# A change to a kernel

A Trainium2 kernel in Tile. Each change is traced through the code before it is run; then its result is given, and at the end why.

## The inputs

From the reference program:

~~~python
kernel_name = 'mk_gnn_resnorm_d2_gnn_r8_f751b6'
~~~

The reference program's inputs, by name, type and shape:

~~~text
x: float32 [6250, 128]
src: int32 [200000]
dst: int32 [200000]
edge_attr_128: float32 [200000, 128]
L0_gnn_Wq: float32 [8, 128, 16]
L0_gnn_Wk: float32 [8, 128, 16]
L0_gnn_Wv: float32 [8, 128, 16]
L0_gnn_Wke: float32 [8, 128, 16]
L0_gnn_Wve: float32 [8, 128, 16]
L0_gnn_gq: float32 [8, 16]
L0_gnn_bq: float32 [8, 16]
L0_gnn_gk: float32 [8, 16]
L0_gnn_bk: float32 [8, 16]
L0_gnn_gv: float32 [8, 16]
L0_gnn_bv: float32 [8, 16]
L0_gnn_gke: float32 [8, 16]
L0_gnn_bke: float32 [8, 16]
L0_gnn_gve: float32 [8, 16]
L0_gnn_bve: float32 [8, 16]
L0_gnn_relk_W: float32 [32, 16]
L0_gnn_relk_b: float32 [16]
L0_gnn_relk_g: float32 [16]
L0_gnn_relk_beta: float32 [16]
L0_gnn_relv_W: float32 [32, 16]
L0_gnn_relv_b: float32 [16]
L0_gnn_relv_g: float32 [16]
L0_gnn_relv_beta: float32 [16]
L0_gnn_z_W: float32 [16, 16]
L0_gnn_z_b: float32 [16]
L0_gnn_z_g: float32 [16]
L0_gnn_z_beta: float32 [16]
L1_gnn_W1: float32 [128, 128]
L1_gnn_b1: float32 [128]
L1_gnn_W2: float32 [128, 128]
L1_gnn_b2: float32 [128]
L1_gnn_W3: float32 [128, 128]
L1_gnn_b3: float32 [128]
~~~

## The kernel

This version passes the check below. Parts that the changes do not touch are left out, as marked.

~~~python
from contextlib import ExitStack
import numpy as np
import concourse.bass as bass
import concourse.tile as tile
from concourse import mybir
from concourse.bass import ds
FT = mybir.dt.float32
BF = mybir.dt.bfloat16
F16 = mybir.dt.float16
I32 = mybir.dt.int32
AF = mybir.ActivationFunctionType
OP = mybir.AluOpType
AX = mybir.AxisListType
PSUM = bass.MemoryType.PSUM
DRAM = bass.MemoryType.DRAM
N, E, H = 6250, 200000, 8
NTL = 49
NP = NTL * 128
NR = 6400
G, T = 56, 28
GE = G and T * 128
EP = G * GE
# ... lines 23 to 27 left out
class Gnn:
    def __init__(self, ctx, tc, et, xt, x, srcg, dstg, dstr, dstj, dstf, ds0, dge, srcf, wt, vec, blk, rows, wl, cst, out):
        self.ctx, self.tc, self.nc = ctx, tc, tc.nc
        self.et, self.xt, self.x, self.srcg, self.dstg = et, xt, x, srcg, dstg
        self.dstr, self.dstj, self.dstf, self.srcf = dstr, dstj, dstf, srcf
        self.ds0, self.dge = ds0, dge
        self.wt, self.vec, self.blk, self.rows, self.wl, self.cst, self.out = wt, vec, blk, rows, wl, cst, out
        self.run()
    def dram(self, name, shape, dt):
        return self.dpool.tile(shape, dt, name=name)
    def run(self):
        ctx, tc, nc = self.ctx, self.tc, self.nc
        self.dpool = ctx.enter_context(tc.tile_pool(name="dram", bufs=1, space=DRAM))
        self.cp = ctx.enter_context(tc.tile_pool(name="cp", bufs=1))
        self.TAB = self.dram("TAB", [NP, 240], FT)
        self.Q3 = self.dram("Q3", [NR, 384], BF)
        self.AGG = self.dram("AGG", [NR, 128], FT)
        self.NID = self.dram("NID", [NP, 1], I32)
# ... lines 46 to 53 stand in the diff
                self.fp = c.enter_context(tc.tile_pool(name="fastc", bufs=1))
                self.fast_l0()
                self.build_a()
                self.fast_l1()
        with cmp.Else():
            with ExitStack() as c:
                self.sp = c.enter_context(tc.tile_pool(name="slowc", bufs=1))
                self.slow_l0()
                self.slow_l1()
    def consts(self):
        nc, cp = self.nc, self.cp
        cst = cp.tile([128, 376], FT, name="cst")
        nc.sync.dma_start(cst, self.cst)
        self.HB, self.PM, self.ident = cst[:, 0:120], cst[:, 120:248], cst[:, 248:376]
        self.bm8 = cp.tile([128, 8], FT, name="bm8")
        nc.vector.tensor_reduce(self.bm8, cst[:, 248:376].rearrange("p (h d) -> p h d", d=16), axis=AX.X, op=OP.add)
        self.vc = cp.tile([128, len(VEC)], FT, name="vc")
        nc.scalar.dma_start(self.vc, self.vec)
        self.eps = cp.tile([128, 1], FT, name="eps")
        nc.vector.memset(self.eps, EPS)
        self.pidx_i = cp.tile([128, 1], I32, name="pidx_i")
        nc.gpsimd.iota(self.pidx_i, pattern=[[0, 1]], base=0, channel_multiplier=1)
        self.pidx = cp.tile([128, 1], FT, name="pidx")
        nc.vector.tensor_copy(self.pidx, self.pidx_i)
        ii = cp.tile([128, 128], I32, name="iota_i")
        nc.gpsimd.iota(ii, pattern=[[1, 128]], base=0, channel_multiplier=0)
        self.iota = cp.tile([128, 128], FT, name="iota")
        nc.vector.tensor_copy(self.iota, ii)
        self.iob = cp.tile([128, 128], BF, name="iob")
        nc.vector.tensor_copy(self.iob, ii)
        self.identb = cp.tile([128, 128], BF, name="identb")
        nc.vector.tensor_copy(self.identb, self.ident)
        nd = self.nd = cp.tile([128, NR // 128], I32, name="nd")
        nc.gpsimd.iota(nd, pattern=[[128, NR // 128]], base=0, channel_multiplier=1)
        nc.sync.dma_start(self.NID.rearrange("(i p) o -> p (i o)", p=128), nd[:, :NTL])
    def exp_ln_table(self):
        nc = self.nc
        i = mybir.InstLoadActFuncSet(name=nc.get_next_instruction_name(), act_func_set_id=6,
                                     engine=mybir.EngineType.Activation)
        nc.scalar.add_instruction(i)
    def col(self, n):
        return self.vc[:, VI[n]:VI[n] + 1]
    def weights(self):
# ... lines 97 to 105 stand in the diff
        self.w123 = cp.tile([128, 3, 128], FT, name="w123")
        nc.sync.dma_start(self.w123, self.wl)
        with tc.tile_pool(name="wp", bufs=1) as wp, tc.tile_pool(name="wps", bufs=2, space=PSUM) as ps:
            wt = wp.tile([128, 5, 128], FT, name="wt_sb")
            nc.sync.dma_start(wt, self.wt)
            blk = wp.tile([128, 5, 128], FT, name="blk_sb")
            nc.scalar.dma_start(blk, self.blk)
            WQ, WK, WV, WKE, WVE = range(5)
            HB, PM = self.HB, self.PM
# ... lines 115 to 120 left out
            mmw(WKE, HB, 120, self.ewu[:, 0:120])
            mmw(WVE, HB, 120, self.ewu[:, 120:240])
            mmw(WQ, HB, 120, self.nwu[:, 0:120])
            mmw(WK, HB, 120, self.nwu[:, 120:240])
            mmw(WV, HB, 120, self.nwu[:, 240:360])
# ... lines 126 to 130 left out
            for yi, g, wi, dst in ((0, "gke", WKE, self.ewt[:, 0:120]), (2, "gve", WVE, self.ewt[:, 120:240]),
                                   (1, "gk", WK, self.nwt[:, 128:248]), (3, "gv", WV, self.nwt[:, 248:368])):
# ... lines 133 to 140 left out
            mmw(WQ, m, 128, self.nwt[:, 0:128])
            def bc(n):
                return self.col(n).to_broadcast([128, 128])
            p = ps.tile([128, 512], FT, name="wpp")
            nc.tensor.matmul(p[:, 0:128], bc("bq"), mq, start=True, stop=True)
            for o, b1, y1, b2, y2, b3 in ((128, "bk", 1, "bke", 0, "kb"), (248, "bv", 3, "bve", 2, "vb")):
                nc.tensor.matmul(p[:, o:o + 120], bc(b1), y[:, y1, :], start=True, stop=False)
                nc.tensor.matmul(p[:, o:o + 120], bc(b2), y[:, y2, :], start=False, stop=False)
                nc.tensor.matmul(p[:, o:o + 120], bc(b3), HB, start=False, stop=True)
            nc.vector.tensor_copy(self.nct, p[:, :368])
# ... lines 151 to 154 left out
    def rsq(self, out, in_, tmp):
        nc = self.nc
        nc.scalar.activation(tmp, in_, AF.Ln, bias=self.eps, scale=1.0 / 16)
        nc.scalar.activation(out, tmp, AF.Exp, scale=-0.5)
    def nodes(self):
        tc, nc = self.tc, self.nc
        B = 7
        with tc.tile_pool(name="np", bufs=2) as wk, tc.tile_pool(name="nps", bufs=2, space=PSUM) as ps:
            zt = wk.tile([128, 384], BF, name="zt")
            nc.vector.memset(zt, 0.0)
            nc.sync.dma_start(self.Q3[NP:NR, :], zt)
            for b in range(NTL // B):
                xb = wk.tile([128, B * 128], FT, name="xb")
                nc.sync.dma_start(xb, self.xt[:, b * B * 128:(b + 1) * B * 128])
                sq = wk.tile([128, B, 360], FT, name="sq")
                for i in range(B):
                    pu = ps.tile([128, 512], FT, name="pu")
                    nc.tensor.matmul(pu[:, :360], xb[:, i * 128:(i + 1) * 128], self.nwu, start=True, stop=True)
                    nc.scalar.activation(sq[:, i, :], pu[:, :360], AF.Square)
                var = wk.tile([128, B * 24], FT, name="var")
                nc.vector.tensor_reduce(var, sq.rearrange("p b (h d) -> p (b h) d", d=15), axis=AX.X, op=OP.add)
                r = wk.tile([128, B, 24], FT, name="r")
                lt = wk.tile([128, B * 24], FT, name="lt")
                self.rsq(r.rearrange("p b h -> p (b h)"), var, lt)
                res = wk.tile([128, B, 368], FT, name="res")
                for i in range(B):
                    pt = ps.tile([128, 512], FT, name="pt")
                    nc.tensor.matmul(pt[:, :368], xb[:, i * 128:(i + 1) * 128], self.nwt, start=True, stop=True)
                    nc.vector.tensor_mul(res[:, i, 0:120].rearrange("p (h d) -> p h d", d=15),
                                         pt[:, 0:120].rearrange("p (h d) -> p h d", d=15),
                                         r[:, i, 0:8].unsqueeze(2).to_broadcast([128, 8, 15]))
                    nc.vector.tensor_mul(res[:, i, 120:128], pt[:, 120:128], r[:, i, 0:8])
                    nc.vector.tensor_mul(res[:, i, 128:368].rearrange("p (h d) -> p h d", d=15),
                                         pt[:, 128:368].rearrange("p (h d) -> p h d", d=15),
                                         r[:, i, 8:24].unsqueeze(2).to_broadcast([128, 16, 15]))
                nc.vector.tensor_add(res, res, self.nct.unsqueeze(1).to_broadcast([128, B, 368]))
                q3 = wk.tile([128, B, 3, 128], BF, name="q3")
                self.split3(wk, [q3[:, :, k, :] for k in range(3)], res[:, :, 0:128], [128, B, 128])
                rows = slice(b * B * 128, (b + 1) * B * 128)
                nc.sync.dma_start(self.TAB[rows, :].rearrange("(b p) f -> p b f", p=128), res[:, :, 128:368])
                nc.sync.dma_start(self.Q3[rows, :].rearrange("(b p) f -> p b f", p=128),
                                  q3.rearrange("p b k f -> p b (k f)"))
# ... lines 197 to 203 left out
    def index(self):
        tc, nc, cp = self.tc, self.nc, self.cp
        NC = NR // 128
        self.OFF = self.dram("OFF", [NR + 128], FT)
        self.OD = self.dram("OD", [NR, 2], FT)
        self.DREL = self.dram("DREL", [G, GE], BF)
        self.bgi = cp.tile([128, G], I32, name="bgi")
        with tc.tile_pool(name="ip", bufs=1) as wk, tc.tile_pool(name="ipr", bufs=3) as wr, \
                tc.tile_pool(name="ips", bufs=1, space=PSUM) as ps:
# ... lines 213 to 229 left out
            jbi = wk.tile([128, NC], I32, name="jbi")
# ... lines 231 to 234 left out
            nc.vector.tensor_scalar(jb, cnt, -1.0, 0.0, op0=OP.add, op1=OP.max)
# ... lines 236 to 238 left out
            for i in range(NC):
                rw = wr.tile([128, 448], I32, name="rw")
                nc.gpsimd.indirect_dma_start(out=rw, out_offset=None, in_=d448,
                                             in_offset=bass.IndirectOffsetOnAxis(ap=jbi[:, i:i + 1], axis=0))
# ... lines 243 to 245 left out
            nc.vector.scalar_tensor_tensor(cnt, jb, 448.0, cnt2, op0=OP.mult, op1=OP.add)
            pT = ps.tile([NC, 128], FT, name="ipT")
            nc.tensor.transpose(pT, cnt, self.ident)
            od = wk.tile([NC, 128, 2], FT, name="od")
            offT = wk.tile([NC, 128], FT, name="offT")
            nc.vector.tensor_copy(offT, pT)
            nc.vector.tensor_copy(od[:, :, 0], pT)
            tail = wk.tile([1, 128], FT, name="tail")
            nc.vector.memset(tail, float(EP))
            nc.sync.dma_start(self.OFF[0:NR].rearrange("(a b) -> a b", b=128), offT)
            nc.sync.dma_start(self.OFF[NR:NR + 128].rearrange("(a b) -> a b", b=128), tail)
            nxt = wk.tile([NC, 128], FT, name="nxt")
            nc.sync.dma_start(nxt, self.OFF[1:NR + 1].rearrange("(a b) -> a b", b=128))
            nc.vector.tensor_sub(od[:, :, 1], nxt, offT)
            dg = wk.tile([NC, 128], FT, name="dgT")
            nc.vector.tensor_copy(dg, od[:, :, 1])
            nc.sync.dma_start(self.DEG.rearrange("(a b) o -> a (b o)", b=128), dg)
            nc.sync.dma_start(self.OD.rearrange("(a b) o -> a (b o)", b=128), od.rearrange("a b o -> a (b o)"))
            dj = wk.tile([G, GE], I32, name="dj")
            nc.scalar.dma_start(dj, self.dstj)
            dr = wk.tile([G, GE], BF, name="drb")
# ... lines 267 to 269 left out
            nc.scalar.dma_start(self.DREL, dr)
            W = EP // 128
            da = wk.tile([128, W], I32, name="da")
            db = wk.tile([128, W], I32, name="db")
            dc = wk.tile([128, W], I32, name="dc")
# ... lines 275 to 280 left out
            nc.vector.tensor_reduce(v[:, 0:1], jf, axis=AX.X, op=OP.max)
            nc.vector.tensor_tensor(jf, da, dc, op=OP.is_equal)
            nc.vector.scalar_tensor_tensor(jg, da, float(N), jf, op0=OP.is_lt, op1=OP.mult)
            nc.vector.tensor_reduce(v[:, 1:2], jg, axis=AX.X, op=OP.max)
            sp = wk.tile([128, G], FT, name="sp")
            nc.vector.tensor_sub(sp, dgf[:, 1, :], dgf[:, 0, :])
            nc.vector.tensor_scalar(sp, sp, -127.0, None, op0=OP.add)
            nc.vector.tensor_reduce(v[:, 2:3], sp, axis=AX.X, op=OP.max)
            nc.vector.tensor_reduce(v[:, 3:4], v[:, 0:3], axis=AX.X, op=OP.max)
            pv = ps.tile([1, 128], FT, name="ipv")
            nc.tensor.transpose(pv, v[:, 3:4], self.ident)
            vm = wk.tile([1, 1], FT, name="vm")
            nc.vector.tensor_reduce(vm, pv, axis=AX.X, op=OP.max)
            nc.vector.tensor_scalar(vm, vm, 0.0, None, op0=OP.is_le)
            fl = cp.tile([1, 1], I32, name="fl")
            nc.vector.tensor_copy(fl, vm)
        return nc.values_load(fl[0:1, 0:1], min_val=0, max_val=1, skip_runtime_bounds_check_because="a comparison's result")
# ... lines 298 to 394 stand in the diff
                nc.gpsimd.indirect_dma_start(out=run, out_offset=None, in_=QF[:, :],
# ... lines 396 to 411 stand in the diff
                nc.vector.tensor_copy(l3[:, 0, :], se)
# ... lines 413 to 455 stand in the diff
        self.A = [self.dram(f"A{c}", [128, NTL, w], F16) for c, (_, w) in enumerate(self.CH)]
        NB = 25
        PAIRS = NP // 2
        with tc.tile_pool(name="ba", bufs=1) as w1, tc.tile_pool(name="bw", bufs=2) as wk, \
                tc.tile_pool(name="bps", bufs=2, space=PSUM) as ps:
            odp = w1.tile([128, NB, 4], FT, name="odp")
            nc.vector.memset(odp, 0.0)
            ov = self.OD.rearrange("(q two) o -> q (two o)", two=2)
            nc.sync.dma_start(odp[:, :24, :], ov[0:3072, :].rearrange("(k p) o -> p k o", p=128))
            nc.sync.dma_start(odp[:64, 24, :], ov[3072:3136, :])
            oi = w1.tile([128, NB, 2], I32, name="oip")
            nc.vector.tensor_copy(oi, odp[:, :, 0:4:2])
            nidp = w1.tile([128, NB, 2], I32, name="nidp")
            nc.gpsimd.iota(nidp, pattern=[[256, NB], [1, 2]], base=0, channel_multiplier=2)
            nidf = w1.tile([128, NB, 2], FT, name="nidf")
            nc.vector.tensor_copy(nidf, nidp)
            par = w1.tile([128, 2], FT, name="par")
            nc.vector.memset(par[:, 0:1], 0.0)
            nc.vector.memset(par[:, 1:2], 49.0)
            lo2 = w1.tile([128, NB * 128, 2], BF, name="lo2")
            hi2 = w1.tile([128, NB * 128, 2], BF, name="hi2")
            io49 = w1.tile([128, 98], BF, name="io49")
# ... lines 478 to 480 left out
            for k0 in range(0, NB, KB):
                sr = wk.tile([128, KB, 2, 64], I32, name="sr")
                for k in range(KB):
                    for q in range(2):
                        nc.gpsimd.indirect_dma_start(out=sr[:, k, q, :], out_offset=None, in_=sf,
                                                     in_offset=bass.IndirectOffsetOnAxis(ap=oi[:, k0 + k, q:q + 1], axis=0))
                sh = [128, KB, 2, 64]
                dg = odp[:, k0:k0 + KB, 1:4:2].unsqueeze(3).to_broadcast(sh)
                it = self.iota[:, :64].unsqueeze(1).unsqueeze(1).to_broadcast(sh)
                m1 = wk.tile(sh, FT, name="m1")
                m2 = wk.tile(sh, FT, name="m2")
                t1 = wk.tile(sh, FT, name="t1")
                ti = wk.tile(sh, I32, name="ti")
                nc.vector.tensor_tensor(m1, it, dg, op=OP.is_lt)
                nc.vector.tensor_tensor(m2, it, dg, op=OP.is_gt)
                nc.vector.tensor_mul(t1, sr, m1)
                nc.vector.tensor_scalar(m2, m2, 12800.0, None, op0=OP.mult)
                nc.vector.tensor_add(t1, t1, m2)
                nc.vector.tensor_tensor(m2, it, dg, op=OP.is_equal)
                nc.vector.tensor_mul(m2, m2, nidf[:, k0:k0 + KB, :].unsqueeze(3).to_broadcast(sh))
                nc.vector.tensor_add(ti, t1, m2)
                li = wk.tile(sh, I32, name="li")
# ... lines 503 to 506 left out
                nc.vector.tensor_add(m2, m2, par.unsqueeze(1).unsqueeze(3).to_broadcast(sh))
                for k in range(KB):
                    for src, dst in ((m1, lo2), (m2, hi2)):
                        pT = ps.tile([128, 128], FT, name="bT")
                        nc.tensor.transpose(pT, src[:, k].rearrange("p q s -> p (q s)"), self.ident)
                        nc.scalar.copy(dst[:, (k0 + k) * 128:(k0 + k + 1) * 128, :], pT.unsqueeze(2).to_broadcast([128, 128, 2]))
            PB = 10
            for c, (n0, w) in enumerate(self.CH):
                at = wk.tile([128, NTL, 512], F16, name="at")
                p0, np_ = n0 // 2, w // 2
                for b in range(0, np_, PB):
                    n = min(PB, np_ - b)
                    ol = wk.tile([128, PB, 128], BF, name="ol", bufs=3)
                    oh = wk.tile([128, PB, 98], BF, name="oh", bufs=3)
                    for o, io, v, m in ((ol, self.iob, lo2, 64), (oh, io49, hi2, 49)):
                        sh = [128, n, m, 2]
                        nc.vector.tensor_tensor(o[:, :n, :].rearrange("p n (m t) -> p n m t", t=2),
                                                io.rearrange("p (m t) -> p m t", t=2).unsqueeze(1).to_broadcast(sh),
                                                v[:, p0 + b:p0 + b + n, :].unsqueeze(2).to_broadcast(sh), op=OP.is_equal)
# ... lines 526 to 535 left out
    def fast_l1(self):
        tc, nc = self.tc, self.nc
        X1 = self.dram("X1", [128, NP], FT)
        with ExitStack() as cx:
            w1 = cx.enter_context(tc.tile_pool(name="f1", bufs=1))
# ... lines 541 to 551 left out
            with tc.tile_pool(name="fp", bufs=2) as wk, tc.tile_pool(name="fps", bufs=1, space=PSUM) as ps:
# ... lines 553 to 576 left out
            with tc.tile_pool(name="gw", bufs=2) as wk, tc.tile_pool(name="gps", bufs=2, space=PSUM) as ps:
# ... lines 578 to 597 left out
                for l in range(3):
# ... lines 599 to 601 left out
                    for c, (n0, w) in enumerate(self.CH):
# ... lines 603 to 614 left out
                        if l < 2:
                            sq = wk.tile([128, 512], FT, name="sqn")
# ... lines 617 to 636 left out
                            o = wk.tile([128, 4, 128], FT, name="of")
# ... lines 638 to 644 left out
    def ranges(self):
        tc, nc = self.tc, self.nc
        self.LH = self.dram("LH", [2, NTL], I32)
        with tc.tile_pool(name="rp", bufs=1) as wk, tc.tile_pool(name="rps", bufs=1, space=PSUM) as ps:
# ... lines 649 to 688 left out
    def slow_l0(self):
        tc, nc = self.tc, self.nc
        self.QK = self.dram("QK", [G * 128, T * 8], FT)
# ... lines 692 to 698 left out
        et = self.et.rearrange("g f c -> (g f) c")
        with tc.tile_pool(name="s1", bufs=2) as wk, tc.tile_pool(name="s1p", bufs=2, space=PSUM) as ps:
            with tc.For_i(0, G) as g:
                g = self.gid(g)
                eb = wk.tile([128, GE], FT, name="eb")
# ... lines 704 to 707 left out
                qk = wk.tile([128, T, 8], FT, name="qk")
                yn = wk.tile([128, T, 120], FT, name="yn")
                for j in range(T):
# ... lines 711 to 717 left out
                    pu = ps.tile([128, 512], FT, name="pu")
                    nc.tensor.matmul(pu[:, :240], e, self.ewu, start=True, stop=True)
                    nc.tensor.matmul(pu[:, 256:496], e, self.ewt, start=True, stop=True)
                    sq = wk.tile([128, 240], FT, name="sq")
                    nc.scalar.activation(sq, pu[:, :240], AF.Square)
                    v = wk.tile([128, 2, 16], FT, name="v")
                    lt = wk.tile([128, 16], FT, name="lt")
# ... lines 725 to 733 left out
                    lt2 = wk.tile([128, 16], FT, name="lt")
# ... lines 735 to 738 left out
                    pr = wk.tile([128, 120], FT, name="pr")
# ... lines 740 to 749 left out
        with tc.tile_pool(name="s2", bufs=2) as wk, tc.tile_pool(name="s2a", bufs=1) as w1, \
                tc.tile_pool(name="s2p", bufs=1, space=PSUM) as ps:
            with tc.For_i(0, NTL) as i:
                i = self.nid(i)
                lo, hi = self.lohi(lh, i)
                mx = w1.tile([128, 8], FT, name="mx")
# ... lines 756 to 760 left out
                for step in range(2):
                    with tc.For_i(lo, hi) as g:
                        g = self.gid(g)
                        qk = wk.tile([128, T, 8], FT, name="qk")
# ... lines 765 to 769 left out
                        for j in range(T):
# ... lines 771 to 778 left out
                            mk = wk.tile([128, 128], FT, name="mk")
# ... lines 780 to 784 left out
                            else:
# ... lines 786 to 792 left out
                                t1 = wk.tile([128, 1], FT, name="t1")
# ... lines 794 to 801 left out
        with tc.tile_pool(name="s3", bufs=2) as wk:
            with tc.For_i(0, G) as g:
# ... lines 804 to 806 left out
                qk = wk.tile([128, T, 8], FT, name="qk")
# ... lines 808 to 811 left out
                for j in range(T):
                    nc.gpsimd.indirect_dma_start(out=ls[:, j, :], out_offset=None, in_=self.LSE[:, :],
                                                 in_offset=bass.IndirectOffsetOnAxis(ap=ix[:, j:j + 1], axis=0))
# ... lines 815 to 828 left out
    def slow_sum(self, fill, dest, src):
        tc, nc = self.tc, self.nc
        with tc.tile_pool(name="ss", bufs=2) as wk, tc.tile_pool(name="ssa", bufs=1) as w1, \
                tc.tile_pool(name="ssp", bufs=1, space=PSUM) as ps:
            with tc.For_i(0, NTL) as i:
                i = self.nid(i)
                lo, hi = self.lohi(self.lh, i)
                acc = w1.tile([128, 128], FT, name="acc")
# ... lines 837 to 839 left out
                with tc.For_i(lo, hi) as g:
# ... lines 841 to 851 left out
                    oh = wk.tile([128, T, 128], FT, name="oh")
# ... lines 853 to 863 left out
        nc.vector.tensor_reduce(s, xv, axis=AX.X, op=OP.add)
# ... lines 865 to 870 left out
        nc.vector.tensor_reduce(v, q, axis=AX.X, op=OP.add)
# ... lines 872 to 875 left out
    def finish_batch(self, wk, ps, b, out):
        nc, B = self.nc, 7
        rows = slice(b * B * 128, (b + 1) * B * 128)
        ag = wk.tile([128, B, 128], FT, name="ag")
# ... lines 880 to 885 left out
        at = wk.tile([128, B, 128], FT, name="at")
# ... lines 887 to 907 left out
    def slow_l1(self):
        tc, nc, cp = self.tc, self.nc, self.sp
# ... lines 910 to 913 left out
        with tc.tile_pool(name="fp", bufs=2) as wk, tc.tile_pool(name="fps", bufs=1, space=PSUM) as ps:
# ... lines 915 to 917 left out
        AL = self.dram("AL", [NR, 128], FT)
        prev = cp.tile([128, NTL, 128], FT, name="prev")
        brow = cp.tile([128, 3, 128], FT, name="brow")
        nc.sync.dma_start(brow, bass.AP(tensor=self.rows.tensor, offset=3 * 128, ap=[[0, 128], [128, 3], [1, 128]]))
        B = 7
        for l in range(3):
            src = self.x1 if l == 0 else xg
            with tc.tile_pool(name="lp", bufs=2) as wk, tc.tile_pool(name="lps", bufs=2, space=PSUM) as ps:
                for b in range(NTL // B):
# ... lines 927 to 929 left out
                    at = wk.tile([128, B, 128], FT, name="at")
                    nc.scalar.copy(at, pT[:, :B, :])
                    ph = ps.tile([128, 8, 128], FT, name="ph")
                    for i in range(B):
                        nc.tensor.matmul(ph[:, i, :], at[:, i, :], self.w123[:, l, :], start=True, stop=True)
                    hs = wk.tile([128, B, 128], FT, name="hs")
                    nc.vector.tensor_mul(hs, ph[:, :B, :], self.isq[:, b * B:(b + 1) * B].unsqueeze(2).to_broadcast([128, B, 128]))
                    nc.sync.dma_start(HT[b * B * 128:(b + 1) * B * 128, :].rearrange("(b p) f -> p b f", p=128), hs)
            def fill(g, ix, m, wk):
                for j in range(T):
                    nc.gpsimd.indirect_dma_start(out=m[:, j, :], out_offset=None, in_=HT[:, :],
                                                 in_offset=bass.IndirectOffsetOnAxis(ap=ix[:, j:j + 1], axis=0))
            self.slow_sum(fill, AL, True)
            if l == 0:
                xg = cp.tile([128, NTL, 128], FT, name="xg")
            with tc.tile_pool(name="lq", bufs=2) as wk:
                for b in range(NTL // B):
                    rows = slice(b * B * 128, (b + 1) * B * 128)
                    bs = slice(b * B, (b + 1) * B)
# ... lines 949 to 953 left out
                    nc.vector.tensor_mul(a, a, self.isq[:, bs].unsqueeze(2).to_broadcast([128, B, 128]))
                    nc.vector.tensor_add(a, a, brow[:, l:l + 1, :].to_broadcast([128, B, 128]))
                    if l < 2:
                        sq = wk.tile([128, B, 128], FT, name="sq")
                        nc.scalar.activation(sq, a, AF.Square)
                        s = wk.tile([128, B], FT, name="s")
                        nc.vector.tensor_reduce(s, sq, axis=AX.X, op=OP.add)
                        nc.scalar.activation(s, s, AF.Sqrt)
                        nc.vector.tensor_scalar(s, s, 1e-8, None, op0=OP.add)
                        nc.vector.reciprocal(s, s)
                        nc.vector.tensor_mul(a, a, s.unsqueeze(2).to_broadcast([128, B, 128]))
# ... lines 965 to 971 left out
                        for i in range(B):
                            t = b * B + i
                            n = min(128, N - t * 128)
                            nc.sync.dma_start(self.out[t * 128:t * 128 + n, :], o[:n, i, :])
def layout(inp):
    def a(n):
        return np.asarray(inp[n])
    def pad(v, n, fill):
        return np.concatenate([v, np.full((n - v.shape[0],) + v.shape[1:], fill, v.dtype)])
    L = "L0_gnn_"
    r = {}
    ea = pad(a("edge_attr_128"), EP, 0)
    r["et"] = np.ascontiguousarray(ea.reshape(G, 128, T, 128).transpose(0, 3, 2, 1).reshape(G, 128, GE))
    x = pad(a("x"), NP, 0)
    r["xt"] = np.ascontiguousarray(x.T)
    r["x"] = x
    src, dst = a("src"), a("dst")
    sp, dp = pad(src, EP, 0), pad(dst, EP, N)
    r["srcg"] = sp.reshape(G * 128, T)
    r["dstg"] = dp.reshape(G * 128, T)
    r["dstr"] = dp.reshape(G, GE)
    r["dstj"] = np.ascontiguousarray(dp.reshape(G, 128, T).transpose(0, 2, 1).reshape(G, GE))
    r["dstf"] = pad(dst, EP + 64, N)
    r["ds0"] = np.ascontiguousarray(dp[::448])
    r["dge"] = np.stack([dp[::GE], dp[GE - 1::GE]])
    r["srcf"] = pad(src, EP + 64, 0)
    hd = [a(L + n).transpose(0, 2, 1).reshape(128, 128) for n in ("Wq", "Wk", "Wv", "Wke", "Wve")]
    r["wt"] = np.ascontiguousarray(np.stack(hd, 1))
    def t8(v):
        return np.tile(v, 8)
    c = [a(L + n).reshape(128) for n in ("gq", "bq", "gk", "bk", "gv", "bv", "gke", "bke", "gve", "bve")]
    c += [t8(a(L + n)) for n in ("relk_g", "relk_b", "relk_beta", "relv_b", "relv_g", "relv_beta")]
    c += [a("L1_gnn_" + n) for n in ("b1", "b2", "b3")]
    r["vec"] = np.ascontiguousarray(np.stack(c, 1))
    def bd(m):
        o = np.zeros((128, 128), m.dtype)
# ... lines 1008 to 1010 left out
    wk, wv = a(L + "relk_W"), a(L + "relv_W")
    r["blk"] = np.ascontiguousarray(np.stack([bd(wk[:16].T), bd(wk[16:].T), bd(wv[:16].T), bd(wv[16:].T), bd(a(L + "z_W"))], 1))
    r["rows"] = np.stack([t8(a(L + "z_b")), t8(a(L + "z_g")), t8(a(L + "z_beta"))] + [a("L1_gnn_" + n) for n in ("b1", "b2", "b3")])
    r["wl"] = np.ascontiguousarray(np.stack([a("L1_gnn_W1"), a("L1_gnn_W2"), a("L1_gnn_W3")], 1))
    hb = np.zeros((16, 15))
    for k in range(1, 16):
        hb[:k, k - 1] = 1.0
        hb[k, k - 1] = -k
        hb[:, k - 1] /= np.sqrt(k * (k + 1.0))
    cst = np.zeros((128, 376), np.float32)
    for h in range(8):
        cst[h * 16:h * 16 + 16, h * 15:h * 15 + 15] = hb
        cst[h * 16:h * 16 + 16, 120 + h * 16:136 + h * 16] = np.eye(16) - 1.0 / 16
    cst[:, 248:376] = np.eye(128)
    r["cst"] = cst
    return r
def kernel(**inputs):
# ... lines 1028 to 1031 left out
    for name, v in layout(inputs).items():
        arrays[f"in_{name}_dram"] = v
        args[name] = nc.dram_tensor(f"in_{name}_dram", v.shape, mybir.dt.from_np(v.dtype), kind="ExternalInput").ap()
    args["out"] = nc.dram_tensor("out_0_dram", (N, 128), FT, kind="ExternalOutput").ap()
# ... lines 1036 to 1039 left out
~~~

## The check

Each version is built for the chip and then run in the instruction-level simulator with its race detector on. The run must end, and the outputs must be finite and agree with the reference within bounds. A version can fail by a data race, a semaphore race, a deadlock, NaN or inf, wrong values, a read of memory that it has not written, or a refusal by the build. The simulator fills memory that was never written with NaN and refuses most reads of bytes that still belong to an earlier tile. Tile gives a tile its slot at its first write; tiles of one tag take their slots in the order in which the code first writes them, while other ready work may be reordered; a deadlock over slots is found when the kernel is built.

## Change 1, to the kernel above

~~~diff
--- before.py
+++ after.py
@@ -46,8 +46,9 @@
         self.DEG = self.dram("DEG", [NR, 1], FT)
         self.exp_ln_table()
         self.consts()
-        self.weights()
-        self.nodes()
+        with tc.tile_pool(name="nwp", bufs=1) as self.nwp:
+            self.weights()
+            self.nodes()
         fast = self.index()
         with tc.If(fast > 0) as cmp:
             with ExitStack() as c:
@@ -97,9 +98,9 @@
         tc, nc, cp = self.tc, self.nc, self.cp
         self.ewu = cp.tile([128, 240], FT, name="ewu")
         self.ewt = cp.tile([128, 240], FT, name="ewt")
-        self.nwu = cp.tile([128, 360], FT, name="nwu")
-        self.nwt = cp.tile([128, 368], FT, name="nwt")
-        self.nct = cp.tile([128, 368], FT, name="nct")
+        self.nwu = self.nwp.tile([128, 360], FT, name="nwu")
+        self.nwt = self.nwp.tile([128, 368], FT, name="nwt")
+        self.nct = self.nwp.tile([128, 368], FT, name="nct")
         self.zm = cp.tile([128, 128], FT, name="zm")
         self.zrows = cp.tile([128, 3, 128], FT, name="zrows")
         nc.sync.dma_start(self.zrows, bass.AP(tensor=self.rows.tensor, offset=0, ap=[[0, 128], [128, 3], [1, 128]]))
@@ -298,97 +299,130 @@
     def fast_l0(self):
         tc, nc = self.tc, self.nc
         HT_ = T // 2
+        PARTS = ((0, 8), (8, 14))
         QF = self.dram("QF", [EP + 128, 8], FT)
         with ExitStack() as c:
             wk = c.enter_context(tc.tile_pool(name="lw", bufs=2))
             w1 = c.enter_context(tc.tile_pool(name="lw1", bufs=1))
             ps = c.enter_context(tc.tile_pool(name="lps", bufs=1, space=PSUM))
-            z = w1.tile([128, 3584], FT, name="mz", tag="eb", bufs=2)
+            c.enter_context(tc.manual_schedule())
+            z = w1.tile([128, 1920], FT, name="mz", tag="sq", bufs=3)
             nc.gpsimd.memset(z, 0.0)
             q = (EP + 128) * 8 // 128
             qv = QF.rearrange("(p a) b -> p (a b)", p=128)
-            for a in range(0, q, 3584):
-                n = min(3584, q - a)
+            for a in range(0, q, 1920):
+                n = min(1920, q - a)
                 nc.sync.dma_start(qv[:, a:a + n], z[:, :n])
             av = self.AGG.rearrange("(p a) b -> p (a b)", p=128)
-            for a in range(0, NR, 3584):
-                n = min(3584, NR - a)
-                nc.scalar.dma_start(av[:, a:a + n], z[:, :n])
-            sidx = w1.tile([128, G, T], I32, name="sidx")
-            nc.scalar.dma_start(sidx, self.srcg.rearrange("(g p) j -> p g j", p=128))
-            S = {}
-            def stage_a(g):
-                eb = w1.tile([128, GE], FT, name="eb", bufs=2)
-                nc.sync.dma_start(eb, self.et[g])
-                ohT = w1.tile([128, GE], BF, name="ohT", bufs=3)
-                nc.sync.dma_start(ohT, bass.AP(tensor=self.DREL.tensor, offset=self.DREL.offset + g * GE, ap=[[0, 128], [1, GE]]))
-                nc.vector.tensor_scalar(ohT, ohT, self.pidx, None, op0=OP.is_equal)
-                qw = wk.tile([128, 384], BF, name="qw")
+            for a in range(0, NR, 1920):
+                n = min(1920, NR - a)
+                nc.sync.dma_start(av[:, a:a + n], z[:, :n])
+            EB, SI, OH, QW, ODW, Y, R1, R2, QK, SQ, L3, M, ACC = ({} for _ in range(13))
+            def hd(ap):
+                return ap.rearrange("p t (h d) -> p t h d", d=15)
+            def load(h):
+                g, hf = divmod(h, 2)
+                eb = EB[h] = w1.tile([128, HT_ * 128], FT, name="eb", bufs=3)
+                nc.sync.dma_start(eb, self.et[g, :, hf * HT_ * 128:(hf + 1) * HT_ * 128])
+                if hf == 0:
+                    si = SI[g] = w1.tile([128, T], I32, name="si", bufs=3)
+                    nc.sync.dma_start(si, self.srcg[g * 128:(g + 1) * 128, :])
+                    oh = OH[g] = w1.tile([128, GE], BF, name="ohT", bufs=3)
+                    nc.sync.dma_start(oh, bass.AP(tensor=self.DREL.tensor, offset=self.DREL.offset + g * GE, ap=[[0, 128], [1, GE]]))
+            def load_win(g):
+                qw = QW[g] = wk.tile([128, 384], BF, name="qw")
                 nc.gpsimd.indirect_dma_start(out=qw, out_offset=None, in_=self.Q3[:, :],
                                              in_offset=bass.IndirectOffsetOnAxis(ap=self.bgi[:, g:g + 1], axis=0))
-                qk = wk.tile([128, T, 8], FT, name="qk")
-                r2v = wk.tile([128, T, 8], FT, name="r2v")
-                ys = []
-                for hf in range(2):
-                    t0 = hf * HT_
-                    sq = wk.tile([128, HT_, 240], FT, name="sq")
-                    for b in range(0, HT_, 2):
-                        pu = ps.tile([128, 2, 240], FT, name="pu", bufs=2)
-                        for k in range(2):
-                            j = t0 + b + k
-                            nc.tensor.matmul(pu[:, k, :], eb[:, j * 128:(j + 1) * 128], self.ewu, start=True, stop=True)
-                        nc.scalar.activation(sq[:, b:b + 2, :], pu, AF.Square)
-                    v = wk.tile([128, HT_ * 16], FT, name="v")
-                    lt = wk.tile([128, HT_ * 16], FT, name="lt")
-                    r1 = wk.tile([128, HT_, 16], FT, name="r1")
-                    nc.vector.tensor_reduce(v, sq.rearrange("p t (h d) -> p (t h) d", d=15), axis=AX.X, op=OP.add)
-                    self.rsq(r1.rearrange("p t h -> p (t h)"), v, lt)
-                    y = w1.tile([128, HT_, 240], FT, name="y", bufs=5)
-                    ys.append(y)
-                    for b in range(0, HT_, 2):
-                        pt = ps.tile([128, 2, 240], FT, name="pt", bufs=2)
-                        for k in range(2):
-                            j = t0 + b + k
-                            nc.tensor.matmul(pt[:, k, :], eb[:, j * 128:(j + 1) * 128], self.ewt, start=True, stop=True)
-                        nc.vector.tensor_mul(y[:, b:b + 2, :].rearrange("p t (h d) -> p (t h) d", d=15),
-                                             pt.rearrange("p t (h d) -> p (t h) d", d=15),
-                                             r1[:, b:b + 2, :].rearrange("p t h -> p (t h)").unsqueeze(2).to_broadcast([128, 32, 15]))
-                        for k in range(2):
-                            nc.gpsimd.indirect_dma_start(
-                                out=y[:, b + k, :], out_offset=None, in_=self.TAB[:, :],
-                                in_offset=bass.IndirectOffsetOnAxis(ap=sidx[:, g, t0 + b + k:t0 + b + k + 1], axis=0),
-                                compute_op=OP.add)
-                    s2 = wk.tile([128, HT_, 240], FT, name="sq")
-                    for b in range(0, HT_, 7):
-                        nc.scalar.activation(s2[:, b:b + 7, :], y[:, b:b + 7, :], AF.Square)
-                    v2 = wk.tile([128, HT_ * 16], FT, name="v")
-                    lt2 = wk.tile([128, HT_ * 16], FT, name="lt")
-                    r2 = wk.tile([128, HT_, 16], FT, name="r1")
-                    nc.vector.tensor_reduce(v2, s2.rearrange("p t (h d) -> p (t h) d", d=15), axis=AX.X, op=OP.add)
-                    self.rsq(r2.rearrange("p t h -> p (t h)"), v2, lt2)
-                    nc.scalar.copy(r2v[:, t0:t0 + HT_, :], r2[:, :, 8:16])
-                    pr = w1.tile([128, HT_, 120], FT, name="pr")
-                    cc = wk.tile([128, HT_, 8], FT, name="cc")
-                    for b in range(0, HT_, 4):
-                        n = min(4, HT_ - b)
-                        pq = ps.tile([128, 4, 128], FT, name="pq")
-                        for k in range(n):
-                            j = t0 + b + k
-                            for m in range(3):
-                                nc.tensor.matmul(pq[:, k, :], ohT[:, j * 128:(j + 1) * 128], qw[:, m * 128:(m + 1) * 128],
-                                                 start=(m == 0), stop=(m == 2))
-                        nc.vector.tensor_mul(pr[:, b:b + n, :], y[:, b:b + n, 0:120], pq[:, :n, 0:120])
-                        nc.scalar.copy(cc[:, b:b + n, :], pq[:, :n, 120:128])
-                    s = wk.tile([128, HT_, 8], FT, name="s")
-                    nc.vector.tensor_reduce(s, pr.rearrange("p t (h d) -> p t h d", d=15), axis=AX.X, op=OP.add)
-                    nc.vector.tensor_mul(s, s, r2[:, :, 0:8])
-                    nc.vector.tensor_add(qk[:, t0:t0 + HT_, :], s, cc)
-                nc.sync.dma_start(QF[g * GE:(g + 1) * GE, :].rearrange("(p j) h -> p (j h)", j=T), qk.rearrange("p j h -> p (j h)"))
-                S[g] = (ohT, ys, qk, r2v)
-            def stage_b(g):
-                od = wk.tile([128, 2], FT, name="odw")
+                od = w1.tile([128, 2], FT, name="odw", bufs=3)
                 nc.gpsimd.indirect_dma_start(out=od, out_offset=None, in_=self.OD[:, :],
                                              in_offset=bass.IndirectOffsetOnAxis(ap=self.bgi[:, g:g + 1], axis=0))
+                ODW[g] = od
+            def onehot(g, a):
+                s = slice(a * GE // 2, (a + 1) * GE // 2)
+                nc.vector.tensor_scalar(OH[g][:, s], OH[g][:, s], self.pidx, None, op0=OP.is_equal)
+            def u_pair(h, b):
+                eb = EB[h]
+                part = 0 if b < 4 else 1
+                if b in (0, 4):
+                    SQ["u", h, part] = w1.tile([128, 8, 240], FT, name="squ", tag="sq", bufs=3)
+                sq = SQ["u", h, part]
+                o = 2 * b - PARTS[part][0]
+                pu = ps.tile([128, 2, 240], FT, name="pu", bufs=2)
+                for k in range(2):
+                    j = 2 * b + k
+                    nc.tensor.matmul(pu[:, k, :], eb[:, j * 128:(j + 1) * 128], self.ewu, start=True, stop=True)
+                nc.scalar.activation(sq[:, o:o + 2, :], pu, AF.Square)
+            def red(kind, h, part, R):
+                t0, t1 = PARTS[part]
+                n = t1 - t0
+                sq = SQ.pop((kind, h, part))
+                if part == 0:
+                    R[h] = w1.tile([128, HT_, 16], FT, name="r" + kind, bufs=2 if kind == "u" else 6)
+                v = wk.tile([128, 128], FT, name="v", bufs=4)
+                nc.vector.tensor_reduce(v[:, :n * 16], sq[:, :n, :].rearrange("p t (h d) -> p (t h) d", d=15), axis=AX.X, op=OP.add)
+                self.rsq(R[h][:, t0:t1, :].rearrange("p t h -> p (t h)"), v[:, :n * 16], v[:, :n * 16])
+            def t_pair(h, b):
+                g, hf = divmod(h, 2)
+                eb = EB[h]
+                if b == 0:
+                    Y[h] = w1.tile([128, HT_, 240], FT, name="y", bufs=6)
+                y = Y[h]
+                pt = ps.tile([128, 2, 240], FT, name="pt", bufs=2)
+                for k in range(2):
+                    j = 2 * b + k
+                    nc.tensor.matmul(pt[:, k, :], eb[:, j * 128:(j + 1) * 128], self.ewt, start=True, stop=True)
+                nc.vector.tensor_mul(y[:, 2 * b:2 * b + 2, :].rearrange("p t (h d) -> p (t h) d", d=15),
+                                     pt.rearrange("p t (h d) -> p (t h) d", d=15),
+                                     R1[h][:, 2 * b:2 * b + 2, :].rearrange("p t h -> p (t h)").unsqueeze(2).to_broadcast([128, 32, 15]))
+                for k in range(2):
+                    j = 2 * b + k
+                    nc.gpsimd.indirect_dma_start(
+                        out=y[:, j, :], out_offset=None, in_=self.TAB[:, :],
+                        in_offset=bass.IndirectOffsetOnAxis(ap=SI[g][:, hf * HT_ + j:hf * HT_ + j + 1], axis=0),
+                        compute_op=OP.add)
+            def y2(h, part, a, n):
+                if a == PARTS[part][0]:
+                    SQ["y", h, part] = w1.tile([128, 8, 240], FT, name="sqy", tag="sq", bufs=3)
+                sq = SQ["y", h, part]
+                o = a - PARTS[part][0]
+                nc.scalar.activation(sq[:, o:o + n, :], Y[h][:, a:a + n, :], AF.Square)
+            def q_quad(h, b):
+                g, hf = divmod(h, 2)
+                t0 = 4 * b
+                n = min(4, HT_ - t0)
+                part = b // 2
+                if b % 2 == 0:
+                    SQ["p", h, part] = w1.tile([128, 8, 120], FT, name="pr", bufs=2)
+                    if b == 0:
+                        SQ["c", h] = wk.tile([128, HT_, 8], FT, name="cc")
+                pr = SQ["p", h, part]
+                o = t0 - PARTS[part][0]
+                pq = ps.tile([128, 4, 128], FT, name="pq")
+                for k in range(n):
+                    j = hf * HT_ + t0 + k
+                    for m in range(3):
+                        nc.tensor.matmul(pq[:, k, :], OH[g][:, j * 128:(j + 1) * 128], QW[g][:, m * 128:(m + 1) * 128],
+                                         start=(m == 0), stop=(m == 2))
+                nc.vector.tensor_mul(pr[:, o:o + n, :], Y[h][:, t0:t0 + n, 0:120], pq[:, :n, 0:120])
+                nc.scalar.copy(SQ["c", h][:, t0:t0 + n, :], pq[:, :n, 120:128])
+            def q_red(h, part):
+                t0, t1 = PARTS[part]
+                pr = SQ.pop(("p", h, part))
+                if part == 0:
+                    SQ["s", h] = wk.tile([128, HT_, 8], FT, name="s")
+                nc.vector.tensor_reduce(SQ["s", h][:, t0:t1, :], hd(pr[:, :t1 - t0, :]), axis=AX.X, op=OP.add)
+            def logits(h):
+                g, hf = divmod(h, 2)
+                s, cc = SQ.pop(("s", h)), SQ.pop(("c", h))
+                if hf == 0:
+                    QK[g] = w1.tile([128, T, 8], FT, name="qk", bufs=4)
+                nc.vector.tensor_mul(s, s, R2[h][:, :, 0:8])
+                nc.vector.tensor_add(QK[g][:, hf * HT_:(hf + 1) * HT_, :], s, cc)
+                if hf:
+                    nc.sync.dma_start(QF[g * GE:(g + 1) * GE, :].rearrange("(p j) h -> p (j h)", j=T),
+                                      QK[g].rearrange("p j h -> p (j h)"))
+            def lse_a(g):
+                od = ODW[g]
                 oi = wk.tile([128, 1], I32, name="oi")
                 nc.vector.tensor_scalar(oi, od[:, 0:1], float(GE * (g + 1)), None, op0=OP.min)
                 run = wk.tile([128, 512], FT, name="run")
@@ -396,16 +430,22 @@
                                              in_offset=bass.IndirectOffsetOnAxis(ap=oi, axis=0))
                 mk = wk.tile([128, 64], FT, name="mk")
                 nc.vector.tensor_scalar(mk, self.iota[:, :64], od[:, 1:2], -BIG, op0=OP.is_ge, op1=OP.mult)
+                SQ["l", g] = (run, mk)
+            def lse_b(g):
+                run, mk = SQ.pop(("l", g))
                 xm = wk.tile([128, 8, 64], FT, name="xm")
                 nc.vector.tensor_add(xm, run.rearrange("p (s h) -> p h s", h=8), mk.unsqueeze(1).to_broadcast([128, 8, 64]))
                 mx = wk.tile([128, 8], FT, name="mx")
                 nm = wk.tile([128, 8], FT, name="nm")
-                se = wk.tile([128, 8], FT, name="se")
                 nc.vector.tensor_reduce(mx, xm, axis=AX.X, op=OP.max)
                 nc.vector.tensor_scalar(nm, mx, -1.0, None, op0=OP.mult)
+                se = wk.tile([128, 8], FT, name="se")
                 for h in range(8):
                     nc.scalar.activation(xm[:, h, :], xm[:, h, :], AF.Exp, bias=nm[:, h:h + 1], accum_out=se[:, h:h + 1])
                 nc.scalar.activation(se, se, AF.Ln)
+                SQ["se", g] = (se, mx)
+            def lse_c(g):
+                se, mx = SQ.pop(("se", g))
                 nc.vector.tensor_add(se, se, mx)
                 l3 = wk.tile([128, 3, 8], BF, name="l3")
                 t = wk.tile([128, 8], FT, name="lt8")
@@ -413,43 +453,102 @@
                 nc.vector.tensor_sub(t, se, l3[:, 0, :])
                 nc.vector.tensor_copy(l3[:, 1, :], t)
                 nc.vector.tensor_sub(l3[:, 2, :], t, l3[:, 1, :])
-                return l3
-            def stage_c(g, l3):
-                ohT, ys, qk, r2v = S.pop(g)
-                pl = ps.tile([128, T, 8], FT, name="pl")
-                for j in range(T):
+                L3[g] = l3
+            def lse_x(g, hf):
+                if hf == 0:
+                    L3["p", g] = ps.tile([128, T, 8], FT, name="pl")
+                pl = L3["p", g]
+                for j in range(hf * HT_, (hf + 1) * HT_):
                     for m in range(3):
-                        nc.tensor.matmul(pl[:, j, :], ohT[:, j * 128:(j + 1) * 128], l3[:, m, :], start=(m == 0), stop=(m == 2))
-                acc = ps.tile([128, 128], FT, name="acc")
-                for hf in range(2):
-                    t0 = hf * HT_
-                    m = wk.tile([128, HT_, 128], FT, name="m")
-                    nc.vector.tensor_sub(m[:, :, 120:128], qk[:, t0:t0 + HT_, :], pl[:, t0:t0 + HT_, :])
-                    wv = wk.tile([128, HT_, 8], FT, name="wv")
-                    nc.vector.tensor_mul(wv, m[:, :, 120:128], r2v[:, t0:t0 + HT_, :])
-                    nc.vector.tensor_mul(m[:, :, 0:120].rearrange("p t (h d) -> p t h d", d=15),
-                                         ys[hf][:, :, 120:240].rearrange("p t (h d) -> p t h d", d=15),
-                                         wv.unsqueeze(3).to_broadcast([128, HT_, 8, 15]))
-                    for b in range(0, HT_, 4):
-                        n = min(4, HT_ - b)
-                        pE = ps.tile([128, 4, 128], BF, name="pE")
-                        for k in range(n):
-                            j = t0 + b + k
-                            nc.tensor.transpose(pE[:, k, :], ohT[:, j * 128:(j + 1) * 128], self.identb)
-                        ohE = wk.tile([128, 4, 128], FT, name="ohE")
-                        nc.scalar.copy(ohE[:, :n, :], pE[:, :n, :])
-                        for k in range(n):
-                            j = t0 + b + k
-                            nc.tensor.matmul(acc, ohE[:, k, :], m[:, b + k, :], start=(j == 0), stop=(j == T - 1))
+                        nc.tensor.matmul(pl[:, j, :], OH[g][:, j * 128:(j + 1) * 128], L3[g][:, m, :], start=(m == 0), stop=(m == 2))
+            def v_m(h):
+                g, hf = divmod(h, 2)
+                t0 = hf * HT_
+                pl = L3["p", g]
+                m = M[h] = wk.tile([128, HT_, 128], FT, name="m")
+                nc.vector.tensor_sub(m[:, :, 120:128], QK[g][:, t0:t0 + HT_, :], pl[:, t0:t0 + HT_, :])
+                wv = wk.tile([128, HT_, 8], FT, name="wv")
+                nc.vector.tensor_mul(wv, m[:, :, 120:128], R2[h][:, :, 8:16])
+                nc.vector.tensor_mul(hd(m[:, :, 0:120]), hd(Y[h][:, :, 120:240]), wv.unsqueeze(3).to_broadcast([128, HT_, 8, 15]))
+            def v_tr(h, b):
+                g, hf = divmod(h, 2)
+                t0 = 4 * b
+                n = min(4, HT_ - t0)
+                pE = ps.tile([128, 4, 128], BF, name="pE")
+                for k in range(n):
+                    j = hf * HT_ + t0 + k
+                    nc.tensor.transpose(pE[:, k, :], OH[g][:, j * 128:(j + 1) * 128], self.identb)
+                ohE = wk.tile([128, 4, 128], FT, name="ohE", bufs=3)
+                nc.scalar.copy(ohE[:, :n, :], pE[:, :n, :])
+                M["e", h, b] = ohE
+            def v_seg(h, b):
+                g, hf = divmod(h, 2)
+                t0 = 4 * b
+                n = min(4, HT_ - t0)
+                ohE = M.pop(("e", h, b))
+                if hf == 0 and b == 0:
+                    ACC[g] = ps.tile([128, 128], FT, name="acc")
+                for k in range(n):
+                    j = hf * HT_ + t0 + k
+                    nc.tensor.matmul(ACC[g], ohE[:, k, :], M[h][:, t0 + k, :], start=(j == 0), stop=(j == T - 1))
+            def v_out(g):
                 ag = wk.tile([128, 128], FT, name="agw")
-                nc.scalar.copy(ag, acc)
+                nc.scalar.copy(ag, ACC.pop(g))
                 nc.gpsimd.indirect_dma_start(out=self.AGG[:, :], in_=ag, in_offset=None, compute_op=OP.add,
                                              out_offset=bass.IndirectOffsetOnAxis(ap=self.bgi[:, g:g + 1], axis=0))
-            for g in range(G + 1):
-                if g < G:
-                    stage_a(g)
-                if g:
-                    stage_c(g - 1, stage_b(g - 1))
+            NH = 2 * G
+            load(0)
+            load(1)
+            for k in range(-1, NH + 5):
+                ev = []
+                def at(key, fn, *a):
+                    ev.append((key, len(ev), fn, a))
+                if 0 <= k + 3 - 1 < NH and k + 2 >= 2:
+                    at(0.0, load, k + 2)
+                if 0 <= k + 1 < NH:
+                    for b in range(7):
+                        at((b + 0.5) / 7, u_pair, k + 1, b)
+                    at(0.70, red, "u", k + 1, 0, R1)
+                    at(1.02, red, "u", k + 1, 1, R1)
+                if 0 <= k < NH:
+                    for b in range(7):
+                        at((b + 0.1) / 7, t_pair, k, b)
+                    if k % 2 == 0:
+                        at(0.05, load_win, k // 2)
+                        at(0.3, onehot, k // 2, 0)
+                    else:
+                        at(0.3, onehot, k // 2, 1)
+                if 0 <= k - 1 < NH:
+                    h = k - 1
+                    at(0.08, y2, h, 0, 0, 4)
+                    at(0.20, y2, h, 0, 4, 4)
+                    at(0.36, red, "y", h, 0, R2)
+                    at(0.40, y2, h, 1, 8, 3)
+                    at(0.50, y2, h, 1, 11, 3)
+                    at(0.66, red, "y", h, 1, R2)
+                    for b in range(4):
+                        at(0.15 + 0.2 * b, q_quad, h, b)
+                    at(0.45, q_red, h, 0)
+                    at(0.90, q_red, h, 1)
+                    at(0.97, logits, h)
+                if k % 2 == 1 and 0 <= (k - 3) // 2 - 1 < G:
+                    g = (k - 3) // 2 - 1
+                    at(0.10, lse_a, g)
+                    at(0.34, lse_b, g)
+                    at(0.55, lse_c, g)
+                    at(0.62, lse_x, g, 0)
+                    at(0.74, lse_x, g, 1)
+                    at(0.78, v_m, 2 * g)
+                    at(0.92, v_m, 2 * g + 1)
+                if k % 2 == 0 and 0 <= (k - 4) // 2 - 1 < G:
+                    g = (k - 4) // 2 - 1
+                    for hf in range(2):
+                        for b in range(4):
+                            at(0.05 + 0.45 * hf + 0.1 * b, v_tr, 2 * g + hf, b)
+                            at(0.12 + 0.45 * hf + 0.1 * b, v_seg, 2 * g + hf, b)
+                    at(0.99, v_out, g)
+                for _, _, fn, a in sorted(ev, key=lambda e: e[:2]):
+                    fn(*a)
     CH = [(c * 512, 512) for c in range(12)] + [(6144, 128)]
     def build_a(self):
         tc, nc = self.tc, self.nc
~~~

### Trace

1. The hunks, in order.
- `run`: `weights()` and `nodes()` run inside a new pool `nwp`.
- `weights`: `nwu`, `nwt`, `nct` move from `cp` to `nwp`.
- `fast_l0` head: adds `tc.manual_schedule()`; `z` becomes [128,1920] under tag `sq`, bufs 3; the AGG clear moves to sync; `sidx` becomes per-group `si`.
- `stage_a` splits into per-half functions; `eb` [128,1792] bufs 3, `ohT` bufs 3, `y` 6, `ru` 2, `ry` 6, `qk` 4, `odw` 3, `pr` 2, `v` 4.
- `stage_b` splits into `lse_a/b/c`; `stage_c` into `lse_x`, `v_m`, `v_tr`, `v_seg`, `v_out`; `ohE` bufs 3.
- A new loop, k from -1 to 116, emits events sorted by key.

2. Are the `nwp` tiles read after the pool closes? The printed readers are in `nodes`, inside the `with`. Parts of the slow path are left out.

3. PSUM: `pu` 2, `pt` 2, `pq`, `pl`, `pE`, `acc` 1 each: 8 banks of 8. `pq` is 4×128×4 = 2048 bytes, one bank.

4. SBUF bytes per partition, padded to 32.
- `lw1`: sq 23040, eb 21504, si 384, ohT 21504, odw 96, ru 1792, ry 5376, y 80640, pr 7680, qk 3584: 165600.
- `lw`: qw 1536, v 2048, cc 896, s 896, oi 64, run 4096, mk 512, xm 4096, mx/nm/se 192, l3 128, lt8 64, m 14336, wv 896, ohE 6144, agw 1024: 36928.
- Printed `cp` tiles: about 9248. Total 211776 against about 212992.
- The old version by the same count: 130368 + 68736 + 9248 + 4384 = 212736. The new total is 960 bytes smaller, so unprinted tiles that fitted before still fit.

5. Loop bounds. `load(k+2)` runs for k = 0..109, covering halves 2..111; halves 0 and 1 are preloaded. `lse_*` runs for g at k = 2g+5, and k = 115 gives g = 55. `v_tr`/`v_seg`/`v_out` run at k = 2g+6, and k = 116 gives g = 55. All 56 groups are covered.

6. Written before read?
- `R1[h]` is written at k = h-1 (0.70, 1.02) and read by `t_pair` at k = h.
- `onehot(g,0)` at k = 2g precedes `q_quad(2g)` at k = 2g+1, which reads columns 0..1791. `onehot(g,1)` at k = 2g+1 precedes `q_quad(2g+1)` at 2g+2.
- `red` part 1 reads `sq[:, :6]`; `u_pair` b = 4..6 writes o = 0, 2, 4, and `y2` writes rows 0..2 and 3..5. `v[:, :96]` is the only part touched.
- `pr` part 1: quads b = 2, 3 write rows 0..3 and 4..5; `q_red` reads `:6` at 0.90.
- `QF` rows of group g+1 are stored in `logits` at k = 2g+4, before `lse_a(g)` at 2g+5.
The in-place `rsq(…, v, v)` is an elementwise Ln on the same bytes. The `AGG` clear covers 6400 columns in 1920, 1920, 1920, 640. No unwritten read appears.

7. Slot lifetimes, first write against the last read of the tile that must leave.
- `eb`: half h read until k = h; h+3 loaded at k = h+1.
- `si`: read until 2g+1; g+3 loaded at 2g+4.
- `qw`: read until 2g+2; g+2 written at 2g+4.
- `odw`: read at 2g+5; g+3 written at 2g+6.
- `y`: read at most at h+5; h+6 written at h+6.
- `ry`: read at most at h+5; h+6 written at h+7.
- `qk`: read at 2g+5; g+4 written at 2g+9.
- `ru`: read at k = h; h+2 written at h+1.
- `sq`, middle trip: `squ` part 0 at 0.07, `sqy` part 0 at 0.08, freed at 0.36, `sqy` part 1 at 0.40, `squ` part 1 at 0.64. Three are live at most, equal to bufs.
- `m`: two written at 2g+5, read at 2g+6, the next pair at 2g+7.
- `pl`, `acc`, `pE`, `pq`: each is read out before the next one is written.
Each of these is satisfied in the written order.

8. `ohT`, bufs 3. The first write is `nc.sync.dma_start(oh, …)` in `load(2g)`, at k = 2g-2, key 0.0. The last readers are `lse_x` at k = 2g+5 and the transposes of `v_tr` at k = 2g+6, the last at key 0.05+0.45+0.3 = 0.80.
- Before the loop: OH[0]. k = 0: OH[1]. k = 2: OH[2]. k = 4: OH[3].
- At k = 4, OH[0] still has readers at k = 5 and k = 6, so all three slots are held.
- At k = 6, key 0.0, OH[4] is loaded while OH[0] is read until 0.80. The written order keeps five tiles live against three slots.
In the old loop OH[g-1] was finished in the trip that loaded OH[g].

9. Does the wait for that slot resolve? In the written order per queue, the cycle through sync runs as follows.
- The OH[3] load (k = 4, key 0.0, sync) waits for the release of OH[0].
- That release waits for the `lse_x(0, …)` matmuls, which read `L3[0]`.
- `L3[0]` comes from `run`, the gather `in_=QF[:, :]` in `lse_a(0)` at k = 5.
- The gather names all of QF, so it follows the QF store of group 1, `logits(3)` at k = 4, key 0.97.
- That store is `nc.sync.dma_start`, written behind the OH[3] load on the same queue.
The loop closes on itself.

10. Would deferring the DMA alone open it? `onehot(3, 0)` sits at k = 6, key 0.3, on VectorE and needs OH[3]. The Trainium skill, "PSUM — Partial Sum Buffer", states that the VectorE queue is strict FIFO and that matmuls start and complete in program order.
- The last `v_tr(1, 3)` transpose of OH[0] is at key 0.80.
- Ahead of it on TensorE are `t_pair(6, b)` for b = 2..5, at keys 0.30 to 0.73.
- `pt` has two slots, so b = 4 needs the `tensor_mul` of b = 2 or b = 3.
- `t_pair(6,2)` has key 2.1/7, about 0.3, level with `onehot`; b = 3 at 0.44 is certainly behind it. So b = 5 at the latest needs a multiply that is queued behind `onehot(3,0)`.
A second cycle forms, without the sync queue.

11. Only moving the OH[3] load, `onehot` and the dependent `q_quad` work back by more than a trip would escape both cycles. The hunk enters `tc.manual_schedule()` and orders every event by hand-set keys. The Trainium skill does not say what that call does; the trace reads it as keeping the written order, and that reading is the remaining uncertainty.

12. Remaining places: the accumulating gathers into `y[:, j, :]` and the scatter to `AGG` are issued from GpSimd on SBUF tiles. `v_seg` starts `acc` at j = 0 and stops at j = 27, alone in its bank. `nc.vector.tensor_mul(wv, …, R2[h][:, :, 8:16])` reads the columns that `r2v` copied before. No diff line adds or removes a hand-written semaphore.

13. Weighing. Space fits narrowly, and indices, coverage and the other tags close. The one fault found is `ohT`: a fourth tile is first written at k = 4 while three are held, and the release of OH[0] depends on work written behind that write. In the written order this is certain, and it comes before any value is computed. The forecast is a deadlock over the `ohT` slots, found when the kernel is built; a space refusal ranks a distant second.

Verdict before the run: it deadlocks (chance of passing: 12 in 100).

### Result

The version deadlocked.

~~~text
DeadlockException: Deadlock detected!
Tile ohT_2019 (needed by I-2020, InstDMACopy from kernel.py::331) is waiting for a slot of tag 'ohT' (without tag= or offset=, a tile's tag is its name) of pool 'lw1' (bufs=3); all of that tag's slots are held by ohT_1262, ohT_1309, ohT_1625.
Tile pq_2349 (needed by I-2350, InstMatmult from kernel.py::404) is waiting for a slot of tag 'pq' (without tag= or offset=, a tile's tag is its name) of pool 'lps' (bufs=1); all of that tag's slots are held by pq_2305.
If the tiles on a line above must be live at the same time, raise bufs= for their tag or give some of them another tag.
  line 1135, in kernel: with tile.TileContext(nc) as tc, ExitStack() as ctx:
~~~

## Trying a fix

Steps 8 and 9 found it: `ohT_2019` is the fourth `ohT` tile, OH[3], and the three listed holders fill bufs=3. `pq_2349`, behind `pq_2305`, is the knock-on stall. The load and `onehot(g, 0)` must follow `v_tr`'s last read; more slots exceed step 4's space.

~~~diff
--- before.py
+++ after.py
@@ -328,6 +328,7 @@
                     si = SI[g] = w1.tile([128, T], I32, name="si", bufs=3)
                     nc.sync.dma_start(si, self.srcg[g * 128:(g + 1) * 128, :])
-                    oh = OH[g] = w1.tile([128, GE], BF, name="ohT", bufs=3)
-                    nc.sync.dma_start(oh, bass.AP(tensor=self.DREL.tensor, offset=self.DREL.offset + g * GE, ap=[[0, 128], [1, GE]]))
+            def load_oh(g):
+                oh = OH[g] = w1.tile([128, GE], BF, name="ohT", bufs=3)
+                nc.sync.dma_start(oh, bass.AP(tensor=self.DREL.tensor, offset=self.DREL.offset + g * GE, ap=[[0, 128], [1, GE]]))
             def load_win(g):
                 qw = QW[g] = wk.tile([128, 384], BF, name="qw")
@@ -516,5 +517,6 @@
                     if k % 2 == 0:
                         at(0.05, load_win, k // 2)
-                        at(0.3, onehot, k // 2, 0)
+                        at(0.85, load_oh, k // 2)
+                        at(1.05, onehot, k // 2, 0)
                     else:
                         at(0.3, onehot, k // 2, 1)
~~~

OH[g+3] is now first written at k = 2g+6, key 0.85, after OH[g]'s last transpose at 0.80. `onehot(g+3, 0)` follows at 1.05, ahead of `q_quad` in the next trip at 0.15. Three slots then suffice, and every wait points backwards in written order. Space is unchanged. The remaining risk is a fault that the deadlock hid, chiefly a race. Chance of passing: 83 in 100.

The patched version passed the check.

The patched version passed, though not on a chip: with the load at 0.85 and `onehot` at 1.05, three `ohT` slots suffice, and no second fault shows. The patch cures the fault. It cuts the load's lead over `onehot(g, 0)` from 2.3 trips to 0.2. Five slots would keep the old lead but need 14336 bytes more; step 4 leaves at most 1216. The try's "must follow" is stricter than the rule: the load may be written before the last read of the tile that it replaces, so long as that read does not depend on work queued behind the load or behind other work that needs the new tile. The two moves were not run separately.

## Why change 1 failed

The rule comes from the check and the message: tiles of one tag share `bufs` slots, each taken at the first write and held until the tile's last use. Where the written order is kept, a pipeline is refused when that write waits for a release that depends on work queued behind it, or behind other work that needs its tile. The original loop was safe because `stage_c(g - 1, …)` was done with its tile before `stage_a(g + 1)` began, so two tiles were live against three slots.

On a chip. The build stops while the instructions are being ordered, so no program exists and nothing reaches a chip.

The trace in hindsight. Steps 8 and 9 decided it, and both hold. Step 11's first sentence is false: moving `onehot` and `q_quad` back by more than a trip is not the only escape. The patched version leaves `q_quad` where it was and moves `onehot(g, 0)` from key 0.3 to 1.05 of the same trip; only the load moves far, from k = 2g-2 to k = 2g, key 0.85. That also removes the second cycle of step 10, since `onehot(3, 0)` now stands behind the trip's `t_pair` and `v_tr` events.

The patched version keeps `tc.manual_schedule()`. The runs agree with step 11's reading that the written order is kept, without settling what the call does in general.

Steps 2 and 4 rested partly on left-out lines. The pass bears out that the space fits and, for the branch that the run took, that the `nwp` tiles are not read too late. It also shows that no other tag's slots, as counted in step 7, stop the build.

To carry over. When a loop is rewritten as a software pipeline, list for each tag the trip and key of the first write and of the last use, and count the tiles live at once against `bufs`. Where the count exceeds `bufs`, check whether the release depends on work written behind the waiting write on the same queue, or behind work on any queue that itself needs the new tile.
